# A change to a kernel

A Trainium2 kernel in raw Bass. Each change is traced through the code before it is run; then its result is given, and at the end why.

## The inputs

From the reference program:

~~~python
kernel_name = 'mk_gnn_ffn_d1_gnn_r32_45f451'
~~~

The reference program's inputs, by name, type and shape:

~~~text
x: float32 [3125, 256]
src: int32 [50000]
dst: int32 [50000]
edge_weight: float32 [50000]
L0_gnn_W1: float32 [256, 256]
L0_gnn_b1: float32 [256]
L0_gnn_W2: float32 [256, 256]
L0_gnn_b2: float32 [256]
L0_gnn_eps: float32 [1]
L0_gnn_offset: float32 [256]
L0_gnn_scale: float32 [256]
L0_ffn_Wr: float32 [256, 8]
L0_ffn_br: float32 [8]
L0_ffn_ln_g: float32 [8, 256]
L0_ffn_ln_b: float32 [8, 256]
L0_ffn_W1: float32 [8, 256, 1024]
L0_ffn_b1: float32 [8, 1024]
L0_ffn_W2: float32 [8, 1024, 256]
L0_ffn_b2: float32 [8, 256]
~~~

## The kernel

This version passes the check below. Parts that the changes do not touch are left out, as marked.

~~~python
from contextlib import ExitStack
import numpy as np
import concourse.bass as bass
from concourse import mybir
ALU = mybir.AluOpType
ACT = mybir.ActivationFunctionType
AX_X = mybir.AxisListType.X
F32 = mybir.dt.float32
F16 = mybir.dt.float16
BF16 = mybir.dt.bfloat16
I32 = mybir.dt.int32
U32 = mybir.dt.uint32
P = 128
def moe_gnn_program(nc, x, src, dst, edge_weight, gW1, gb1, gW2, gb2, geps, goffset, gscale,
                    Wr, br, ln_g, ln_b, W1, b1, W2, b2, sum_d):
    N, D = x.shape
    E = src.shape[0]
    NE, _, H = W1.shape
    KC, HC = D // P, H // P
    NT = (N + P - 1) // P
    LAST = N - (NT - 1) * P
    NB = NT
    EC = (E + P - 1) // P
    EFULL = E // P
    EREST = E - EFULL * P
    CH = (80, 104, 104, EC - 288)
    NCH = len(CH)
    HB = 8
# ... lines 29 to 37 left out
    SWB = 3
    LAG = 5
    SR = 2 * HB
# ... lines 41 to 45 left out
    XSCALE = 1024.0
    KTOP = 2
    LN_EPS, GNN_EPS = 1e-5, 1e-10
# ... lines 49 to 56 left out
    G = 5
# ... lines 58 to 61 left out
    with ExitStack() as ctx:
        def sb(name, shape, dt):
            return ctx.enter_context(nc.sbuf_tensor(name, shape, dt))
        def sem(name):
            return ctx.enter_context(nc.semaphore(name))
        bank = [ctx.enter_context(nc.psum_tensor(f"bank{i}", [P, 512], F32)) for i in range(8)]
        Wall = sb("Wall", [P, 2 * NE * WE], F16)
        RA = sb("RA", [P, (NT + 1) * D], F32)
        RB = sb("RB", [P, NT * D], F32)
# ... lines 71 to 79 left out
        x_in = f32view(Wall, w2f, NT * D).rearrange("p (t d) -> p t d", d=D)
        x_parts = f32view(Wall, w2f + NT * D, NT * D).bitcast(F16).rearrange("p (t d) -> p t d", d=2 * D)
# ... lines 82 to 143 left out
        after = f32view(Wall, at, P).bitcast(F16)[0:NB, :]
# ... lines 145 to 179 left out
        for q in range(2):
            for lst, n in ((xhi, D // 2), (xlo, D // 2), (hhi, H // 2), (hlo, H // 2)):
                lst.append(RA[:, at:at + n].bitcast(F16))
                at += n
            h32.append(RA[:, at:at + H])
            at += H
            ysb.append(RA[:, at:at + D])
# ... lines 187 to 197 left out
        iota_i = RA[:, 0:2 * P].bitcast(I32)
        iota_f = sb("iota_f", [P, P], F32)
        iota_h = sb("iota_h", [P, 256], F16)
# ... lines 201 to 221 left out
        lnt = sb("lnt", [P, 4, NT], F32)
        rstd = sb("rstd", [P, NT], F32)
        nmr = sb("nmr", [P, NT], F32)
# ... lines 225 to 227 left out
        stats = small[:, 0:NT * 6].rearrange("p (t s) -> p t s", s=6)
# ... lines 229 to 256 left out
        slot_hi = RA[:, 0:RC * 2 * FT].rearrange("p (c k n) -> p c k n", k=2, n=FT)
        SCH = RC // 5
        edges_in = sem("edges_in")
        x_group = [sem(f"x_group{g}") for g in range(NT // G)]
# ... lines 261 to 272 left out
        eps_in = sem("eps_in")
        w_peak = sem("w_peak")
        w_rows = sem("w_rows")
        w_tops = sem("w_tops")
        scale_ready = sem("scale_ready")
# ... lines 278 to 283 stand in the diff
        idx_back = sem("idx_back")
        idx_mm = sem("idx_mm")
        x1_cleared = sem("x1_cleared")
        x_early = sem("x_early")
        x_late = sem("x_late")
        stats_done = sem("stats_done")
        var_ready = sem("var_ready")
        root_done = sem("root_done")
# ... lines 292 to 296 left out
        dve_step = sem("dve_step")
        act_step = sem("act_step")
        pool_step = sem("pool_step")
        xl_done = sem("xl_done")
        eps_ready = sem("eps_ready")
        acc_set = sem("acc_set")
        acc_zeroed = sem("acc_zeroed")
# ... lines 304 to 321 left out
        agg_mm = sem("agg_mm")
# ... lines 323 to 372 left out
        def groups(c):
            return (CH[c] + RG - 1) // RG
        def group_cols(c, k):
            return range(k * RG, min((k + 1) * RG, CH[c]))
        def sort_tick(c, k):
            return 1 + k * (CH[c] - 22) // CH[c + 1]
        def records_tick(c):
            return sort_tick(c, CH[c + 1] - 1) + 3
        def rank_ticks(c):
            n, whole = groups(c), CH[c - 2] if c > 1 else CH[0] - HB + 5
# ... lines 383 to 405 left out
        def _(sp):
# ... lines 407 to 412 left out
            for g in range(NT // G):
                full = G - 1 if g == NT // G - 1 else G
                at = g * G * P
                sp.dma_start(x_in[:, G * g:G * g + full, :], x[at:at + full * P, :].rearrange("(t p) d -> p t d", p=P)
                             ).then_inc(x_group[g], 16)
            sp.dma_start(x_in[0:LAST, NT - 1, :], x[FULL:N, :]).then_inc(x_group[NT // G - 1], 16)
# ... lines 419 to 427 left out
            for g in range(NT // G):
                sp.wait_ge(xl_done, G * (g + 1))
# ... lines 430 to 433 left out
            sp.dma_start(xl_d[FULL:N, :], x_parts[0:LAST, NT - 1, :]).then_inc(xl_stored, 16)
# ... lines 435 to 462 left out
            for e, n in CONV_LOAD.items():
                if n == 1:
                    sp.wait_ge(recs_taken, NCH)
# ... lines 466 to 472 left out
            def store_rows(g, rows, dst_d, ready):
                sp.wait_ge(ready, G * (g + 1))
                last = g == NT // G - 1
                full = G - 1 if last else G
# ... lines 477 to 479 left out
                if last:
# ... lines 481 to 494 left out
        def _(pool):
            steps = [0]
            def link(ins):
                steps[0] += 1
                ins.then_inc(pool_step, 1)
                pool.wait_ge(pool_step, steps[0])
# ... lines 501 to 503 left out
            pool.nop().then_inc(const_done, 1)
            link(pool.memset(x_in[:, NT - 1, :], 0.0))
            pool.nop().then_inc(const_done, 1)
            link(pool.iota(iota_i[:, 0:256], [[1, 256]], base=0, channel_multiplier=0))
            link(pool.tensor_copy(iota_h[:, :], iota_i[:, 0:256]))
# ... lines 509 to 528 left out
            pool.nop().then_inc(const_done, 1)
# ... lines 530 to 538 left out
            link(pool.tensor_copy(own_h[0:NB, :], ident[0:NB, 0:NB]))
            link(pool.tensor_copy(own_h[32:N2, :], ident[32:N2, 32:N2]))
            pool.nop().then_inc(const_done, 1)
            link(pool.iota(iota_i[:, 0:2 * P], [[1, P], [0, 2]], base=P, channel_multiplier=0))
            link(pool.tensor_copy(rep, iota_i[:, 0:2 * P].rearrange("p (n c) -> p n c", c=2)))
# ... lines 544 to 556 stand in the diff
                for t in range(T0[c], T0[c] + CH[c]):
                    if t >= RING:
                        of = max(k for k in range(NCH) if T0[k] <= t - RING)
                        k = t - RING - T0[of]
                        pool.wait_ge(agg_mm, SB[of] + (SN[of] if k == CH[of] - 1 else k + NB))
# ... lines 562 to 579 left out
            for t in range(NT):
                pool.wait_ge(xn_coef, t // G + 1)
                pool.tensor_scalar(xn[:, t, :], x1[:, t, :], rstd[:, t:t + 1], nmr[:, t:t + 1],
# ... lines 583 to 608 left out
        def _(pe):
            mm = nc.tensor.matmul
            pe.nop().then_inc(ft_mm, 2)
            pe.nop().then_inc(up_mm, 4)
            pe.nop().then_inc(down_mm, 2)
# ... lines 614 to 617 left out
            def column_counts(c, k):
                pe.wait_ge(oh_built, sum(groups(j) for j in range(c)) + k + 1)
                for t in group_cols(c, k):
                    m = mm(ranks[0:NB, t:t + 1], e_oh[c % 2][:, :, t], one_h[:, 0:1], start=True, stop=True)
                m.then_inc(col_counts, 1)
            def starts_of_blocks(c):
                pe.wait_ge(totals_ready, c + 1)
                mm(ranks[0:NB, 160:161], above[0:NB, 0:NB], incl[:, CH[c] - 1:CH[c]], start=True, stop=True).then_inc(block_starts, 1)
            def ends_of_pairs(c):
                pe.wait_ge(pairs_ready, c + 1)
                mm(ranks[0:NB, 164:165], upto[0:NB, 0:NB], pairs_n, start=True, stop=True).then_inc(pair_ends, 1)
            def row_of_codes(c):
                pe.wait_ge(codes_ready, c + 1)
                mm(ranks[0:1, 192:192 + SN[c]], down_h, sel[:, 0:SN[c]], start=True, stop=True)
                mm(ranks[0:1, 320:320 + SN[c]], delta_h, sel[:, 0:SN[c]], start=True, stop=True)
                mm(ranks[0:SN[c], 450:451], sel[:, 0:SN[c]], delta_h, start=True, stop=True).then_inc(code_row, 1)
            def places(c, k):
# ... lines 635 to 641 left out
                mm(o, above_big[:, :], e_oh[c % 2][:, :, cols[0]:cols[-1] + 1], start=True, stop=False)
                mm(o, unit_h, spread_d[n % 3][:, :, 0:len(cols)], start=False, stop=True).then_inc(place_mm, 1)
# ... lines 644 to 657 left out
            def sort_step(c, k):
                n, s = T0[c] + k, (T0[c] + k) % SR
                if n % HB == 0:
                    pe.wait_ge(lanes_built, n // HB + 1)
# ... lines 662 to 664 left out
                mm(bank[0][:, 0:PAY * SN[c]], lo_hot[:, n // HB % 2, n % HB // 2, :, n % 2],
                   hi_word[:, s, 0:2 * SN[c]].bitcast(F16), start=k == 0, stop=k == CH[c] - 1).then_inc(sort_mm, 1)
# ... lines 667 to 669 left out
            def indices_by_tile(c):
                pe.wait_ge(idx_back, c + 1)
                mm(misc[:, P:P + CH[c]], idx_t[0:SN[c], :], tile_hot[c % 2][0:SN[c], 0:CH[c]], start=True, stop=True).then_inc(idx_mm, 1)
# ... lines 673 to 681 left out
            def agg_step(c, i):
# ... lines 683 to 687 left out
                if i < CH[c]:
                    t = T0[c] + i
                    pe.wait_ge(gathered[t % RING], 16 * (t // RING + 1))
                o = agg_out(n)
                high, low = (Sw[:, n // HB % SWB, k, n % HB // 2, :, n % 2] for k in range(2))
# ... lines 693 to 698 stand in the diff
                pe.wait_ge(staged[load % 2], 16 * (load // 2 + 1))
                if j:
                    pe.wait_ge(w_done, j)
                for hc in range(HC // 2):
                    for kc in range(KC):
                        w = kc * H + (HC // 2 * a + hc) * P
                        m = mm(misc[:, hc:hc + 1], stages[load % 2][:, w:w + P],
# ... lines 706 to 711 left out
            mm(misc[0:1, 0:P], w_max[:, 0:1], ident[:, :], start=True, stop=True).then_inc(w_rows, 1)
            ends_of_pairs(0)
            pe.wait_ge(w_tops, 1)
            mm(misc[:, 200:201], ones[0:1, :], w_top, start=True, stop=True).then_inc(scale_mm, 1)
# ... lines 716 to 722 left out
            for i in range(CH[0]):
                sort_step(0, i)
                if i >= HB:
                    rank_part(1, i - HB)
# ... lines 727 to 729 left out
            for c in range(NCH):
                k = 0
                for i in range(SN[c]):
                    agg_step(c, i)
                    if c + 1 < NCH:
                        while k < CH[c + 1] and sort_tick(c, min(k + LAG, CH[c + 1] - 1)) < i:
# ... lines 736 to 741 left out
                    if c + 2 < NCH:
                        rank_part(c + 2, i)
                    if c + 1 == NCH and i + 1 in CONV_AT:
# ... lines 745 to 747 left out
            for n in range(-2, NT + 2 * G + 3):
# ... lines 749 to 765 left out
                if 0 <= t < NT:
# ... lines 767 to 769 left out
                    for oc in range(KC):
                        for kc in range(KC):
                            m = mm(bank[2 + t % 2][:, oc * P:oc * P + P], gw1[:, kc, oc * P:oc * P + P],
# ... lines 773 to 775 left out
                if 0 <= t < NT:
# ... lines 777 to 779 left out
                    mm(bank[4][:, 0:D], one_b[:, :], gb2_rows, start=True, stop=False)
                    for kc in range(KC):
                        m = mm(bank[4][:, 0:D], h1T[t % 2][:, kc * P:kc * P + P], gw2[:, kc, :],
# ... lines 783 to 785 left out
                if 0 <= t < NT:
                    pe.wait_ge(r_out, t + 1)
                    for kc in range(KC):
                        m = mm(misc[:, t * NE:(t + 1) * NE], xT[t % 2][:, kc * P:kc * P + P], Wr_sb[:, kc, :],
# ... lines 790 to 792 left out
            mm(misc[:, 0:NE], above[:, :], cnt[:, 0:NE], start=True, stop=True)
            mm(misc[:, 32:32 + NE], ones[:, :], cnt[:, 0:NE], start=True, stop=True)
            mm(misc[0:NE, 64:65], cnt[:, 0:NE], ones[:, 0:1], start=True, stop=True).then_inc(counts_mm, 1)
            pe.wait_ge(room_ready, 1)
            mm(misc[0:NE, 96:97], upto[0:NE, 0:NE], room_f[0:NE, 32:33], start=True, stop=True).then_inc(ends_mm, 1)
            pe.wait_ge(past_ready, 1)
            mm(misc[0:1, 128:128 + FT], one_h32[0:NE, :], past[0:NE, 0:FT], start=True, stop=True).then_inc(table_mm, 1)
            for c in range(RC):
# ... lines 801 to 805 left out
                m = mm(bank[0][:, 0:2 * FT], slot_lo[:, c, :], slot_hi[:, c, :, :].rearrange("p k n -> p (k n)"),
# ... lines 807 to 817 left out
            def up(t, q, ex):
                e = pe.snap(ex * WE)
                pe.wait_ge(fx_split, 2 + t + 1)
                for hb in range(2):
                    pe.wait_ge(gelu_done, 2 * t + hb + 1)
                    for hc in range(HC // 2 * hb, HC // 2 * (hb + 1)):
                        o = bank[2 * q + hb][:, (hc % 4) * P:(hc % 4) * P + P]
                        for kc in range(KC):
                            w = [Wall[:, bass.ds(e + (part * KC + kc) * H + hc * P, P)] for part in range(2)]
                            xh, xo = xhi[q][:, kc * P:kc * P + P], xlo[q][:, kc * P:kc * P + P]
                            mm(o, w[0], xh, start=kc == 0, stop=False)
                            mm(o, w[0], xo, start=False, stop=False)
                            m = mm(o, w[1], xh, start=False, stop=kc == KC - 1)
                    m.then_inc(up_mm, 1)
            def down(t, q, ex):
# ... lines 833 to 835 left out
                for hc in range(HC):
                    w = Wall[:, bass.ds(ew2 + hc * 2 * D, 2 * D)]
                    hh, hl = hhi[q][:, hc * P:hc * P + P], hlo[q][:, hc * P:hc * P + P]
                    m = mm(bank[4 + q][:, 0:2 * D], hh, w, start=hc == 0, stop=hc == HC - 1)
                    if hc < HC - 1:
                        mm(bank[4 + q][:, 0:D], hl, Wall[:, bass.ds(ew2 + hc * 2 * D, D)], start=False, stop=False)
                    if hc == HC - 2:
                        last = hlo[q][:, (HC - 1) * P:HC * P]
                        mm(bank[4 + q][:, 0:D], last, Wall[:, bass.ds(ew2 + (HC - 1) * 2 * D, D)], start=False, stop=False)
# ... lines 845 to 862 left out
                down(t, q % 2, ex[q])
        @block.scalar
        def _(act):
            act.nop().then_inc(gelu_done, 4)
# ... lines 867 to 878 stand in the diff
            act.wait_ge(act_step, 1)
            act.activation(eps1[:, :], eps1[:, :], ACT.Copy, scale=w_scale[:, 0:1]).then_inc(eps_ready, 1)
            def words(n):
                act.wait_ge(steps_built, n // HB + 1)
                S = SN[max(c for c in range(NCH) if T0[c] <= n)]
                for k in range(2):
                    last = act.activation(hi_word[:, n % SR, k * S:(k + 1) * S], hi_hot[:, n // HB % 2, n % HB // 2, 0:S, n % 2],
                                          ACT.Copy, scale=pay[k][:, n:n + 1])
                last.then_inc(words_built, 1)
            def sw_low(n):
                act.wait_ge(sw_hi, n // HB + 1)
                high, low = (Sw[:, n // HB % SWB, k, n % HB // 2, :, n % 2] for k in range(2))
                act.activation(low, high, ACT.Copy,
# ... lines 892 to 900 stand in the diff
            for n in range(LEAD):
                sw_low(n)
            for c in range(NCH - 1):
                k = 0
                for i in range(SN[c]):
                    while k < CH[c + 1] and sort_tick(c, k) <= i:
# ... lines 907 to 910 left out
            def w1_high(e, a, load):
# ... lines 912 to 915 left out
                act.activation(Wall[:, e * WE + a * H:e * WE + (a + 1) * H], stages[load % 2][:, a * H:(a + 1) * H], ACT.Copy,
                               scale=biasT[:, 64 + KC * e + a:65 + KC * e + a]).then_inc(w_hi, 1)
            def w2_high(g, a):
                act.wait_ge(staged_late[late_stage(g)], 16 * late_staged(g))
                act.activation(w2_part(LATE[g], a, 0), w2_staged(g, a), ACT.Copy, scale=WSCALE).then_inc(w_hi, 1)
            act.wait_ge(g_scaled, 1)
            act.wait_ge(recs_taken, NCH)
# ... lines 923 to 936 left out
            for n in range(-2, NT + 2 * G + 3):
                t = n + 2
                if 0 <= t < NT:
# ... lines 940 to 942 left out
                    act.activation(aggT[t % 2], bank[t % 2][:, 0:D], ACT.Copy, scale=w_back[:, 0:1]).then_inc(t_out, 1)
                t = n - 2 * G - 3
                if 0 <= t < NT:
# ... lines 946 to 948 left out
                    act.activation(xT[t % 2], bank[5 + t % 2][:, 0:D], ACT.Copy).then_inc(r_out, 1)
                t = n + 1
                if 0 <= t < NT:
                    act.wait_ge(h1_mm, t + 1)
                    if t >= 2:
                        act.wait_ge(h2_mm, t - 1)
                    for oc in range(KC):
                        act.activation(h1T[t % 2][:, oc * P:oc * P + P], bank[2 + t % 2][:, oc * P:oc * P + P], ACT.Relu,
                                       bias=biasT[:, 96 + oc:97 + oc]).then_inc(h1_out, 1)
# ... lines 958 to 970 stand in the diff
            for c in range(RC // SCH):
                act.wait_ge(slot_hi_built, c + 1)
                for col in range(c * SCH, (c + 1) * SCH):
                    k, t = divmod(col, NT)
                    m = act.activation(slot_hi[:, col, 1, :], slot_hi[:, col, 1, :], ACT.Copy, scale=gate[:, k, t:t + 1])
# ... lines 976 to 981 left out
            def x_high(t, q):
                act.wait_ge(ft_mm, 2 + t + 1)
                act.wait_ge(up_mm, 2 * t + 2)
                act.activation(xhi[q], bank[6 + q][:, 0:D], ACT.Copy).then_inc(fx_hi, 1)
            def expert_word(group):
                return act.value_load(exp_tab[0:1, bass.ds(group, 1)], min_val=0, max_val=NE ** (XR + 1) - 1)
            def gelu(t, q, word, k):
                e = act.snap((word // NE ** k) % NE * HC)
                act.wait_ge(h_split, t + 1)
                for hb in range(2):
                    act.wait_ge(up_mm, 4 + 2 * t + hb + 1)
                    for hc in range(HC // 2 * hb, HC // 2 * (hb + 1)):
                        m = act.activation(h32[q][:, hc * P:hc * P + P], bank[2 * q + hb][:, (hc % 4) * P:(hc % 4) * P + P],
                                           ACT.Gelu, bias=b1T[:, bass.ds(e + hc, 1)], scale=1.0 / WSCALE)
                    m.then_inc(gelu_done, 1)
            def y_scale(t, q):
                act.wait_ge(y_out, 2 + t + 1)
                act.activation(ysb[q], ysb[q], ACT.Copy, scale=slot_gate[:, bass.ds(t, 1)]).then_inc(y_scaled, 1)
# ... lines 1000 to 1016 left out
        def _(dve):
            steps = [0]
            def link(ins):
                steps[0] += 1
                ins.then_inc(dve_step, 1)
                dve.wait_ge(dve_step, steps[0])
            dve.nop().then_inc(fx_split, 2)
            dve.nop().then_inc(h_split, 2)
            dve.nop().then_inc(y_out, 2)
            dve.nop().then_inc(y_free, 2)
# ... lines 1027 to 1031 left out
            def column_hots(c, k):
                cols = group_cols(c, k)
                n, c0 = len(cols), T0[c] + k * RG
                number = blk_rep[:, :, 0:n] if c else iota_h[:, 0:NB].rearrange("p (b a) -> p b a", a=1).to_broadcast([P, NB, n])
# ... lines 1036 to 1038 left out
            def totals(c):
                C = CH[c]
                dve.wait_ge(col_counts, sum(groups(j) for j in range(c + 1)))
                link(dve.tensor_tensor_scan(incl[:, 0:C], ones[0:NB, 0:C], ranks[0:NB, 0:C], 0.0, ALU.mult, ALU.add))
                dve.nop().then_inc(totals_ready, 1)
            def bases(c):
                C = CH[c]
                dve.wait_ge(block_starts, c + 1)
                link(dve.tensor_copy(rank_s, ranks[0:NB, 160:161]))
                link(dve.scalar_tensor_tensor(out=base[:, 0:C], in0=incl[:, 0:C], scalar=rank_s, in1=ranks[0:NB, 0:C],
                                              op0=ALU.add, op1=ALU.subtract))
# ... lines 1050 to 1056 left out
                link(dve.scalar_tensor_tensor(out=pairs_n, in0=last_n, scalar=1.0, in1=first_n, op0=ALU.add, op1=ALU.subtract))
                link(dve.tensor_tensor(pairs_n, pairs_n, some_n, ALU.mult))
                dve.nop().then_inc(pairs_ready, 1)
            def codes(c):
                C, S = CH[c], SN[c]
                dve.wait_ge(pair_ends, c + 1)
                link(dve.tensor_copy(ends_n, ranks[0:NB, 164:165]))
                link(dve.tensor_tensor(starts_n, ends_n, pairs_n, ALU.subtract))
                link(dve.tensor_tensor(delta_n, starts_n, first_n, ALU.subtract))
# ... lines 1066 to 1068 left out
                dve.tensor_scalar(after[:, 0:S], iota_h[0:NB, 0:S], starts_n, None, ALU.is_ge)
# ... lines 1070 to 1075 left out
                dve.nop().then_inc(codes_ready, 1)
            def step_table(c):
                C, S = CH[c], SN[c]
                h = slice(SB[c] // PACK, (SB[c] + S) // PACK)
                dve.wait_ge(code_row, c + 1)
                link(dve.tensor_scalar(blk_tab[:, SB[c]:SB[c] + S], ranks[0:1, 192:192 + S], -float(D), float(NB * D), ALU.mult, ALU.add))
                link(dve.scalar_tensor_tensor(out=row_t[:, 0:S], in0=ranks[0:1, 320:320 + S], scalar=-1.0, in1=iota_h[0:1, 0:S],
                                              op0=ALU.mult, op1=ALU.add))
                link(dve.tensor_tensor(tile_col[0:S, :], part_i[0:S, :], ranks[0:S, 450:451], ALU.subtract))
                link(dve.tensor_scalar(row_i[:, 0:S], row_t[:, 0:S], float(C - 1), float(T0[c]), ALU.min, ALU.add))
                link(dve.tensor_scalar(row_i[:, 0:S], row_i[:, 0:S], RING - 1, None, ALU.bitwise_and))
                link(dve.tensor_copy(row_t[:, 0:S], row_i[:, 0:S]))
                four = row_t[:, 0:S].rearrange("p (h k) -> p h k", k=PACK)
                for k in range(PACK - 2, -1, -1):
                    link(dve.scalar_tensor_tensor(out=slot_tab[:, h] if k == 0 else four[:, :, k], in0=four[:, :, k + 1],
                                                  scalar=float(RING), in1=four[:, :, k], op0=ALU.mult, op1=ALU.add))
                if c >= 2:
                    dve.wait_ge(idx_mm, c - 1)
                link(dve.tensor_scalar(tile_hot[c % 2][0:S, 0:C], iota_f[0:S, 0:C], tile_col[0:S, :], None, ALU.is_equal))
                dve.nop().then_inc(steps_ready, 1)
# ... lines 1096 to 1110 left out
            def lanes(c):
                C, c0 = CH[c], T0[c]
# ... lines 1113 to 1120 left out
            def rank_part(c, i):
# ... lines 1122 to 1131 left out
                if i == at["table"]:
                    step_table(c)
# ... lines 1134 to 1141 left out
            def moments(lo, hi):
                m0, v0, m1, v1 = (stats[:, lo:hi, k] for k in (1, 2, 4, 5))
                mean, dev, var = (lnt[:, k, lo:hi] for k in range(3))
                link(dve.tensor_tensor(mean, m0, m1, ALU.add))
                link(dve.tensor_tensor(dev, m0, m1, ALU.subtract))
                link(dve.tensor_tensor(var, v0, v1, ALU.add))
                link(dve.scalar_tensor_tensor(out=dev, in0=dev, scalar=0.25, in1=dev, op0=ALU.mult, op1=ALU.mult))
                link(dve.scalar_tensor_tensor(out=var, in0=var, scalar=1.0 / D, in1=dev, op0=ALU.mult, op1=ALU.add))
            def refine(r_, v_, tmp):
                link(dve.reciprocal(r_, r_))
                link(dve.tensor_tensor(tmp, r_, r_, ALU.mult))
                link(dve.scalar_tensor_tensor(out=tmp, in0=tmp, scalar=-0.5, in1=v_, op0=ALU.mult, op1=ALU.mult))
                link(dve.scalar_tensor_tensor(out=r_, in0=tmp, scalar=1.5, in1=r_, op0=ALU.add, op1=ALU.mult))
            def coefficients(nth, lo, hi):
                dve.wait_ge(root_done, nth)
                refine(rstd[:, lo:hi], lnt[:, 2, lo:hi], lnt[:, 1, lo:hi])
                link(dve.scalar_tensor_tensor(out=nmr[:, lo:hi], in0=lnt[:, 0, lo:hi], scalar=-0.5, in1=rstd[:, lo:hi],
                                              op0=ALU.mult, op1=ALU.mult))
# ... lines 1160 to 1167 left out
            def weight_halves(at):
                link(dve.tensor_scalar(w_s[:, at], ew[:, at], w_scale[:, 0:1], None, ALU.mult))
                link(dve.tensor_copy(pay_h[0][:, at, 0], w_s[:, at]))
                link(dve.tensor_tensor(pay_h[1][:, at, 0], w_s[:, at], pay_h[0][:, at, 0], ALU.subtract))
            head, rest = slice(0, CH[0]), slice(CH[0], EC)
# ... lines 1173 to 1176 left out
            dve.nop().then_inc(w_peak, 1)
# ... lines 1178 to 1181 left out
            dve.nop().then_inc(w_tops, 1)
# ... lines 1183 to 1190 left out
            link(dve.tensor_scalar(w_back[:, :].bitcast(I32), w_exp[:, 0:1], 23, None, ALU.logical_shift_left))
            dve.nop().then_inc(scale_ready, 1)
            dve.wait_ge(const_done, 4)
            codes(0)
# ... lines 1195 to 1223 stand in the diff
                h = (w + 1) // 2
                number = lambda rows: rep[:, 0:rows, :].rearrange("p (a n) c -> p a n c", a=1).to_broadcast([P, h, rows, 2])
                along = lambda a, rows: (a[:, n:n + 2 * h].rearrange("p (h a c) -> p h a c", a=1, c=2)
                                         .to_broadcast([P, h, rows, 2]))
                if j >= 2:
                    dve.wait_ge(sort_mm, n - HB)
                dve.tensor_tensor(hi_hot[:, s, 0:h, 0:SN[c], :], number(SN[c]), along(step_h, SN[c]), ALU.is_equal
                                  ).then_inc(steps_built, 1)
                dve.tensor_tensor(lo_hot[:, s, 0:h, :, :], number(P), along(lane_h, P), ALU.is_equal).then_inc(lanes_built, 1)
            def records(c):
                S, at = SN[c], slice(SB[c], SB[c] + SN[c])
                dve.wait_ge(sort_mm, T0[c] + CH[c])
                sorted_halves = bank[0][:, 0:PAY * S].rearrange("p (k n two) -> p k n two", k=2, two=2)
                node, high, index, low = (sorted_halves[:, k, :, 1 - h] for k in range(2) for h in range(2))
                if c:
                    dve.wait_ge(idx_turned, c)
                dve.tensor_copy(idx_s[:, 0:S], index)
                dve.tensor_copy(rec_w[:, at], high)
                dve.tensor_copy(rec_key[:, at], node)
                link(dve.tensor_copy(step_f[:, 0:S], low))
                dve.nop().then_inc(idx_out, 1)
                link(dve.scalar_tensor_tensor(out=rec_r[:, at], in0=rec_w[:, at], scalar=0.0, in1=rec_w[:, at],
                                              op0=ALU.is_equal, op1=ALU.add))
                link(dve.reciprocal(rec_r[:, at], rec_r[:, at]))
                link(dve.tensor_tensor(rec_r[:, at], rec_r[:, at], step_f[:, 0:S], ALU.mult))
            def indices_back(c):
                dve.wait_ge(idx_turned, c + 1)
                dve.wait_ge(steps_ready, c + 1)
                link(dve.tensor_copy(idx_t[0:SN[c], :], bank[7][0:SN[c], 0:P]))
                dve.nop().then_inc(idx_back, 1)
            def indices(c):
                C, c0 = CH[c], T0[c]
                dve.wait_ge(idx_mm, c + 1)
                link(dve.tensor_scalar(step_f[:, 0:C], bank[7][:, P:P + C], 0.0, -float(P), ALU.is_gt, ALU.mult))
# ... lines 1258 to 1285 stand in the diff
                along = lambda a: (a[:, n:n + HB].rearrange("p (h a c) -> p h a c", a=1, c=2)
                                   .to_broadcast([P, HB // 2, P, 2]))
                if j >= SWB:
                    dve.wait_ge(agg_mm, (j - SWB + 1) * HB)
                high = Sw[:, s, 0, :, :, :]
                link(dve.tensor_tensor(high, number, along(rec_key), ALU.is_equal))
                dve.tensor_tensor(high, high, along(rec_w), ALU.mult).then_inc(sw_hi, 1)
# ... lines 1293 to 1295 left out
            def agg_add(n, at):
# ... lines 1297 to 1300 left out
                a = (acc_odd if n % 2 else RA)[:, bass.ds(at, D)]
                dve.tensor_tensor(a, a, agg_out(n), ALU.add).then_inc(agg_added, 1)
            def w1_low(j):
                e, a = CONV[j]
                dve.wait_ge(w_hi, j + 1)
                dve.scalar_tensor_tensor(out=Wall[:, e * WE + (KC + a) * H:e * WE + (KC + a + 1) * H],
                                         in0=stages[CONV_LOAD[e] % 2][:, a * H:(a + 1) * H], scalar=biasT[:, 64 + KC * e + a:65 + KC * e + a],
                                         in1=Wall[:, e * WE + a * H:e * WE + (a + 1) * H],
                                         op0=ALU.mult, op1=ALU.subtract)
# ... lines 1310 to 1313 left out
            def w2_low(g, a):
                e = LATE[g]
                dve.wait_ge(w_hi, len(CONV) + 2 * g + a + 1)
                dve.scalar_tensor_tensor(out=w2_part(e, a, 1), in0=w2_staged(g, a), scalar=WSCALE, in1=w2_part(e, a, 0),
                                         op0=ALU.mult, op1=ALU.subtract).then_inc(w_done, 1)
            def late(j):
                w2_low(j // 2, j % 2)
            dve.wait_ge(acc_zeroed, 1)
# ... lines 1322 to 1324 left out
            for j in range(LEAD // HB):
                sw_batch(j)
            for c in range(NCH):
                k = 0
                for i in range(SN[c]):
                    if c + 2 < NCH:
                        rank_part(c + 2, i)
                    if c + 1 < NCH:
                        while k < CH[c + 1] and sort_tick(c, k) - 1 <= i:
                            sort_batch((T0[c + 1] + k) // HB, min(HB, CH[c + 1] - k))
                            k += HB
                        if i == records_tick(c):
                            records(c + 1)
                        if i == records_tick(c) + 2:
                            indices_back(c + 1)
                        if i == records_tick(c) + 4:
                            indices(c + 1)
                    at = rows_of(SB[c] + i)
                    if (SB[c] + i) % HB == 0 and SB[c] + i + LEAD < STEPS:
                        sw_batch((SB[c] + i + LEAD) // HB)
                    agg_add(SB[c] + i, at)
                    if c + 1 == NCH and i in CONV_AT:
                        w1_low(CONV_AT[i])
                if c == 0:
                    dve.wait_ge(gb2_in, 16)
                    for part in range(3):
                        link(dve.tensor_copy(gb2parts[:, part, :], gb2raw[:, :]))
                        if part < 2:
                            link(dve.tensor_tensor(gb2raw[:, :], gb2raw[:, :], gb2parts[:, part, :], ALU.subtract))
                    dve.nop().then_inc(gb2_ready, 1)
                    dve.wait_ge(bias_mm, 2)
                    link(dve.tensor_scalar(biasT[:, 64:80], biasT[:, 64:80], WSCALE, None, ALU.mult))
                    dve.nop().then_inc(g_scaled, 1)
            dve.wait_ge(agg_mm, STEPS)
# ... lines 1359 to 1372 stand in the diff
                    dve.scalar_tensor_tensor(out=h2[:, u, :], in0=h2[:, u, :], scalar=mean1[:, u:u + 1], in1=gsc_bc,
                                             op0=ALU.subtract, op1=ALU.mult).then_inc(centred, 1)
                if 0 <= u < NT:
                    dve.wait_ge(centred, u + 1)
                    dve.wait_ge(x_shift, u // G + 1)
                    dve.scalar_tensor_tensor(out=x1[:, u, :], in0=h2[:, u, :], scalar=rstd[:, u:u + 1], in1=x1[:, u, :],
# ... lines 1379 to 1381 left out
                    nstat += 1
                if n in LATE_AT:
                    late(LATE_AT[n])
                if n < NT:
                    dve.wait_ge(h2_relu, n + 1)
                    row_stats(h2, n)
                    nstat += 1
                if n % G == G - 1:
                    g = n // G
                    dve.wait_ge(stats_done, nstat)
                    moments(G * max(g - 1, 0), min(G * (g + 1), NT))
                    if g < NT // G:
                        w = slice(G * g, G * (g + 1))
                        link(dve.tensor_scalar(mean1[:, w], lnt[:, 0, w], 0.5, None, ALU.mult))
                        link(dve.tensor_scalar(lnt[:, 2, w], lnt[:, 2, w], GNN_EPS, None, ALU.add))
                    if g:
                        w = slice(G * (g - 1), G * g)
                        v_, u_ = lnt[:, 2, w], lnt[:, 3, w]
                        link(dve.tensor_scalar(u_, v_, LN_EPS, None, ALU.add))
                        link(dve.scalar_tensor_tensor(out=v_, in0=u_, scalar=LN_EPS, in1=v_, op0=ALU.mult, op1=ALU.add))
                        link(dve.reciprocal(u_, u_))
# ... lines 1403 to 1409 stand in the diff
                flat = oh.rearrange("p b t -> p (b t)")
                cflat = cum.rearrange("p b t -> p (b t)")
                link(dve.tensor_tensor_scan(cflat, one_h[:, 0:1].to_broadcast([P, B * T]), flat, 0.0, ALU.mult, ALU.add))
                link(dve.tensor_copy(cprev[:, 1:B], cum[:, 0:B - 1, T - 1]))
                link(dve.memset(cprev[:, 0:1], 0.0))
                link(dve.tensor_tensor(cnt[:, 0:B], cum[:, :, T - 1], cprev[:, 0:B], ALU.subtract))
                dve.nop().then_inc(counts_ready, 1)
                dve.wait_ge(counts_mm, nth)
# ... lines 1418 to 1424 left out
                link(dve.tensor_tensor(first[:, 0:B], first[:, 0:B], room_f[:, 0:B], ALU.subtract))
                link(dve.tensor_tensor(first[:, 0:B], first[:, 0:B], misc[:, 0:B], ALU.add))
                dve.nop().then_inc(room_ready, 1)
                link(dve.scalar_tensor_tensor(out=first[:, 0:B], in0=first[:, 0:B], scalar=-1.0, in1=cprev[:, 0:B],
                                              op0=ALU.add, op1=ALU.subtract))
# ... lines 1430 to 1434 left out
                dve.wait_ge(ends_mm, nth)
                link(dve.tensor_scalar(ends[0:B, :], misc[0:B, 96:97], 1.0 / P, None, ALU.mult))
                link(dve.tensor_scalar(past[0:B, 0:S], iota_h[0:B, 0:S], ends[0:B, 0:1], None, ALU.is_ge))
                dve.nop().then_inc(past_ready, 1)
                dve.wait_ge(table_mm, nth)
# ... lines 1440 to 1445 left out
            link(dve.tensor_tensor(lg, bank[7][:, 0:NT * NE].rearrange("p (t e) -> p t e", e=NE), bc_e(lnt[:, 1, :]), ALU.mult))
# ... lines 1447 to 1457 left out
            link(dve.tensor_tensor(r_e, topv[:, 1, :], topv[:, 0, :], ALU.subtract))
            dve.nop().then_inc(top_ready, 1)
# ... lines 1460 to 1464 left out
            dve.nop().then_inc(pos_ready, 1)
            link(dve.tensor_tensor(pos_hi, r_posf, pos_lo, ALU.subtract))
# ... lines 1467 to 1497 left out
            dve.nop().then_inc(slots_ready, 1)
            for j in range(2):
                late(2 * len(LATE) - 2 + j)
            def x_low(t, q):
                dve.wait_ge(fx_hi, t + 1)
                dve.wait_ge(up_mm, 2 * t + 2)
                dve.tensor_tensor(xlo[q], bank[6 + q][:, 0:D], xhi[q], ALU.subtract).then_inc(fx_split, 1)
            def h_parts(t, q):
# ... lines 1506 to 1509 left out
                dve.tensor_tensor(hlo[q], h32[q], hhi[q], ALU.subtract).then_inc(h_split, 1)
# ... lines 1511 to 1554 left out
~~~

## The check

Each version is built for the chip and then run in the instruction-level simulator with its race detector on. The run must end, and the outputs must be finite and agree with the reference within bounds. A version can fail by a data race, a semaphore race, a deadlock, NaN or inf, wrong values, a read of memory that it has not written, or a refusal by the build. The simulator fills memory that was never written with NaN and refuses most reads of bytes that still belong to an earlier tile.

## Change 1, to the kernel above

~~~diff
--- before.py
+++ after.py
@@ -278,6 +278,9 @@
         scale_mm = sem("scale_mm")
         hi_rows = sem("hi_rows")
         xl_rows = sem("xl_rows")
+        sums_done = sem("sums_done")
+        squares_done = sem("squares_done")
+        ln_ready = sem("ln_ready")
         sw_hi = sem("sw_hi")
         idx_out = sem("idx_out")
         idx_turned = sem("idx_turned")
@@ -544,13 +547,19 @@
             pool.memset(lane_h[:, EC:], 0.0)
             link(pool.memset(step_h[:, EC:], 0.0))
             pool.nop().then_inc(const_done, 1)
-            pool.memset(RA[:, :], 0.0).then_inc(acc_zeroed, 1)
             link(pool.tensor_copy(own_rep, own_h.rearrange("p (b a) -> p b a", a=1).to_broadcast([N2, NB, RG])))
             link(pool.tensor_copy(blk_rep, iota_h[:, 0:NB].rearrange("p (b a) -> p b a", a=1).to_broadcast([P, NB, RG])))
             pool.nop().then_inc(const_done, 1)
-            for t in range(NT):
-                pool.wait_ge(hi_rows, t + 1)
-                pool.tensor_tensor(x_parts[:, t, D:2 * D], x_in[:, t, :], x_parts[:, t, 0:D], ALU.subtract).then_inc(xl_done, 1)
+            for n in range(NT + 1):
+                if n < NT:
+                    pool.wait_ge(hi_rows, n + 1)
+                    pool.tensor_scalar(x_in[:, n, :], x_in[:, n, :], rstd[:, n:n + 1], nmr[:, n:n + 1], ALU.mult, ALU.add
+                                       ).then_inc(xl_rows, 1)
+                if n:
+                    pool.wait_ge(xl_rows, n)
+                    pool.tensor_tensor(x_parts[:, n - 1, D:2 * D], x_in[:, n - 1, :], x_parts[:, n - 1, 0:D], ALU.subtract
+                                       ).then_inc(xl_done, 1)
+            pool.memset(RA[:, :], 0.0).then_inc(acc_zeroed, 1)
             pool.wait_ge(xl_stored, 16 * (NT // G + 1))
             for c in range(NCH):
                 pool.wait_ge(recs_taken, c + 1)
@@ -693,6 +702,9 @@
                 mm(o, high, ring[:, bass.ds(at, D)], start=True, stop=False)
                 mm(o, low, ring[:, bass.ds(at, D)], start=False, stop=False)
                 mm(o, high, ring[:, bass.ds(at + D, D)], start=False, stop=True).then_inc(agg_mm, 1)
+                if c >= NCH - 2:
+                    mm(bank[4][:, 0:D], iota_h[:, 0:P], rep_rows, start=True, stop=True)
+            rep_rows = iota_h[:, 0:D]
             def ln_b_product(j):
                 e, a = CONV[j]
                 load = CONV_LOAD[e]
@@ -867,12 +879,23 @@
             def root(nth, lo, hi):
                 act.wait_ge(var_ready, nth)
                 act.activation(rstd[:, lo:hi], lnt[:, 2, lo:hi], ACT.Sqrt).then_inc(root_done, 1)
-            def rows_high(lo, hi):
-                for t in range(lo, hi):
-                    act.wait_ge(xl_rows, t + 1)
-                    act.activation(x_parts[:, t, 0:D], x_in[:, t, :], ACT.Copy).then_inc(hi_rows, 1)
-            root(1, 0, 2 * G)
-            rows_high(0, 2 * G)
+            passed = lambda t: x_parts[:, t, 0:D].bitcast(BF16)
+            for t in range(NT):
+                if t % G == 0:
+                    act.wait_ge(x_group[t // G], 32 if t // G == NT // G - 1 else 16)
+                last = act.activation(passed(t), x_in[:, t, :], ACT.Copy, accum_out=lnt[:, 3, t:t + 1])
+            last.then_inc(sums_done, 1)
+            act.wait_ge(sums_done, 1)
+            act.activation(lnt[:, 0, :], lnt[:, 3, :], ACT.Copy, scale=-1.0 / D).then_inc(sums_done, 1)
+            act.wait_ge(sums_done, 2)
+            for t in range(NT):
+                last = act.activation(passed(t), x_in[:, t, :], ACT.Square, bias=lnt[:, 0, t:t + 1], accum_out=lnt[:, 1, t:t + 1])
+            last.then_inc(squares_done, 1)
+            root(1, 0, NT)
+            act.wait_ge(ln_ready, 1)
+            for t in range(NT):
+                act.activation(x_parts[:, t, 0:D], x_in[:, t, :], ACT.Identity, scale=rstd[:, t:t + 1], bias=nmr[:, t:t + 1]
+                               ).then_inc(hi_rows, 1)
             act.wait_ge(eps_in, 16)
             act.wait_ge(scale_ready, 1)
             act.activation(eps1[:, :], eps1[:, :], ACT.Copy, bias=1.0).then_inc(act_step, 1)
@@ -892,9 +915,6 @@
                                scale=rec_r[:, n:n + 1]).then_inc(sw_built, 1)
             for n in range(CH[0]):
                 words(n)
-                if n == HB - 1:
-                    root(2, 2 * G, NT)
-                    rows_high(2 * G, NT)
                 if n == SR:
                     act.wait_ge(bias_mm, 1)
                     act.activation(biasT[:, :], bank[7][:, 0:P], ACT.Copy).then_inc(bias_mm, 1)
@@ -958,13 +978,13 @@
                 t = n
                 if t > 0 and t % G == 0 and t <= NT + G:
                     g = t // G - 1
-                    root(3 + g, G * max(g - 1, 0), min(G * (g + 1), NT))
+                    root(2 + g, G * max(g - 1, 0), min(G * (g + 1), NT))
                 if 0 <= t < NT:
                     act.wait_ge(h2_mm, t + 1)
                     act.activation(h2[:, t, :], bank[4][:, 0:D], ACT.Relu).then_inc(h2_relu, 1)
                 if n in LATE_AT:
                     late(LATE_AT[n])
-            act.wait_ge(var_ready, 4 + NT // G)
+            act.wait_ge(var_ready, 3 + NT // G)
             act.activation(lnt[:, 1, :], lnt[:, 3, :], ACT.Sqrt).then_inc(root_done, 1)
             act.wait_ge(top_ready, 1)
             act.activation(gate[:, 1, :], r_e, ACT.Exp).then_inc(exp_done, 1)
@@ -1195,29 +1215,25 @@
             for k in range(min(groups(0), 3)):
                 spread(0, k)
             weight_halves(head)
-            def row_moments(h, lo, hi):
-                for t in range(lo, hi):
-                    if t % G == 0:
-                        dve.wait_ge(x_group[t // G], 32 if t // G == NT // G - 1 else 16)
-                    dve.bn_stats(stats[:, t, :], x_in[:, t, :]).then_inc(stats_done, 1)
-                dve.wait_ge(stats_done, hi)
-                moments(lo, hi)
-                link(dve.tensor_scalar(lnt[:, 2, lo:hi], lnt[:, 2, lo:hi], LN_EPS, None, ALU.add))
+            def variances():
+                dve.wait_ge(squares_done, 1)
+                link(dve.tensor_scalar(lnt[:, 2, :], lnt[:, 1, :], 1.0 / D, LN_EPS, ALU.mult, ALU.add))
                 dve.nop().then_inc(var_ready, 1)
-            row_moments(0, 0, 2 * G)
-            step_table(0)
+            def scale_and_shift():
+                dve.wait_ge(root_done, 1)
+                refine(rstd[:, :], lnt[:, 2, :], lnt[:, 1, :])
+                link(dve.tensor_scalar(rstd[:, :], rstd[:, :], XSCALE, None, ALU.mult))
+                link(dve.tensor_tensor(nmr[:, :], lnt[:, 0, :], rstd[:, :], ALU.mult))
+                dve.nop().then_inc(ln_ready, 1)
             for k in range(groups(0)):
                 if k >= 3:
                     spread(0, k)
                 take_places(0, k)
+                if k == 1:
+                    variances()
+                if k == 2:
+                    scale_and_shift()
             lanes(0)
-            def normalised(nth, lo, hi):
-                coefficients(nth, lo, hi)
-                link(dve.tensor_scalar(rstd[:, lo:hi], rstd[:, lo:hi], XSCALE, None, ALU.mult))
-                link(dve.tensor_scalar(nmr[:, lo:hi], nmr[:, lo:hi], XSCALE, None, ALU.mult))
-                for t in range(lo, hi):
-                    dve.tensor_scalar(x_in[:, t, :], x_in[:, t, :], rstd[:, t:t + 1], nmr[:, t:t + 1], ALU.mult, ALU.add
-                                      ).then_inc(xl_rows, 1)
             def sort_batch(j, w):
                 n, s = j * HB, j % 2
                 c = max(k for k in range(NCH) if T0[k] <= n)
@@ -1258,28 +1274,28 @@
                 link(dve.scalar_tensor_tensor(out=rec_i[:, c0:c0 + C], in0=bank[7][:, P:P + C], scalar=float(KOFF), in1=step_f[:, 0:C],
                                               op0=ALU.add, op1=ALU.add))
                 dve.nop().then_inc(recs_taken, 1)
-            normalised(1, 0, 2 * G)
             dve.wait_ge(const_done, 5)
+            sort_batch(0, HB)
             for n in range(CH[0]):
+                if n % HB == 0 and n + HB < CH[0]:
+                    sort_batch(n // HB + 1, HB)
+                if n == 0:
+                    step_table(0)
                 if n == HB:
-                    row_moments(1, 2 * G, NT)
                     node_and_index(rest)
-                    normalised(2, 2 * G, NT)
                     weight_halves(rest)
                     dve.nop().then_inc(payload_set, 1)
                     dve.wait_ge(const_done, 6)
                 if n >= HB:
                     rank_part(1, n - HB)
-                if n % HB == 0:
-                    sort_batch(n // HB, HB)
+            records(0)
+            indices_back(0)
+            indices(0)
             dve.wait_ge(xl_done, NT)
             dve.wait_ge(eps_ready, 1)
             for g in range(NT // G):
                 rows = slice(G * g, G * (g + 1))
                 dve.tensor_scalar(x_in[:, rows, :], x_in[:, rows, :], eps1[:, 0:1], None, ALU.mult).then_inc(acc_set, 1)
-            records(0)
-            indices_back(0)
-            indices(0)
             def sw_batch(j):
                 n, s = j * HB, j % SWB
                 number = rep.rearrange("p (a n) c -> p a n c", a=1).to_broadcast([P, HB // 2, P, 2])
@@ -1359,14 +1375,14 @@
             link(dve.memset(x1[:, NT - 1, :], 0.0))
             dve.nop().then_inc(x1_cleared, 1)
             dve.wait_ge(mlp_in, 80)
-            nstat = NT
+            nstat = 0
             def row_stats(rows, t):
                 dve.bn_stats(stats[:, t, :], rows[:, t, :]).then_inc(stats_done, 1)
             for n in range(NT + G + 1):
                 u = n - G
                 if n > 0 and n % G == 0:
                     g = n // G - 1
-                    coefficients(3 + g, G * max(g - 1, 0), min(G * (g + 1), NT))
+                    coefficients(2 + g, G * max(g - 1, 0), min(G * (g + 1), NT))
                     if g:
                         dve.nop().then_inc(xn_coef, 1)
                 if 0 <= u < NT:
@@ -1403,7 +1419,7 @@
                         link(dve.tensor_tensor(u_, u_, v_, ALU.mult))
                     dve.nop().then_inc(var_ready, 1)
             dve.nop().then_inc(var_ready, 1)
-            dve.wait_ge(root_done, 4 + NT // G)
+            dve.wait_ge(root_done, 3 + NT // G)
             refine(lnt[:, 1, :], lnt[:, 3, :], lnt[:, 2, :])
             link(dve.tensor_tensor(lnt[:, 1, :], lnt[:, 1, :], lnt[:, 3, :], ALU.mult))
             def place(nth, B, T, oh, cum, work, S, pos, table, misc=bank[7]):
~~~

### Trace

1. Hunks, in order.
 - Three semaphores are added: `sums_done`, `squares_done`, `ln_ready`.
 - Pool: the `RA` memset moves below the row loop. That loop now writes `x_in` normalised (`xl_rows`), then the low half one tile behind (`xl_done`).
 - PE: `agg_step` gains a matmul into `bank[4][:, 0:D]` for `c >= NCH - 2`.
 - ACT: sums and squares through `accum_out` into `lnt` rows 3 and 1, minus the mean into row 0, one `root(1, 0, NT)`, then Identity into `x_parts`. The second root inside the `words` loop goes.
 - ACT later: root indices and the last `var_ready` drop by one.
 - DVE: `row_moments` and `normalised` give way to `variances` and `scale_and_shift`. `step_table(0)` moves later, sort batches run one ahead, and `records(0)`, `indices_back(0)`, `indices(0)` precede `acc_set`.
 - DVE later: `nstat = 0`, and the `coefficients` index and final `root_done` drop by one.

2. Memset of `RA`. Could it now wipe something live? `iota_i` lies in `RA`, and its printed readers on Pool are all inside `link`. `own_rep` and `blk_rep` used to be written right behind an unlinked memset. Had they lain in `RA`, the passing version would have had two unordered writes, so they lie elsewhere. The accumulator's consumer still has `dve.wait_ge(acc_zeroed, 1)` before the aggregation loop. That closes it.

3. ACT statistics, first trips. At t = 0 ACT waits `x_group[0]` at 16, and at the last group 32, the full count of the two DMAs. `passed(t)` is a 16-bit to 16-bit bitcast of D contiguous elements, and `BF16` is defined at the top. Each accumulator lands in its own fp32 `lnt[:, 3, t]`. ACT is strict FIFO, but a same-engine read needs a completion wait: `last.then_inc(sums_done, 1)` then `wait_ge(sums_done, 1)` supplies it, and the wait at 2 covers the bias read of `lnt[:, 0, :]`. The same waits separate the two writes of `passed(t)`.

4. Is the accumulator rounded to bf16? The Trainium skill's activation tables page says fp32 results are added, so the discarded bf16 output does not enter the sum. Square with bias -mean gives sum (x-mean)^2. `variances` multiplies by 1/D and adds `LN_EPS`, matching what the moments gave.

5. Scale arithmetic. `refine` starts from sqrt(var) in `rstd`, takes `lnt[:, 1, :]` as scratch, and its squares were already consumed. After `XSCALE`, `nmr = (-mean) * rstd`. The old form used the sum of two half means times -0.5, the same value. `ln_ready` follows linked steps. All operands are SBUF [P,1] or [P,NT] fp32 and legal for ACT, DVE and Pool.

6. Rows. ACT at t reads `x_in` and writes the high half, then `hi_rows`. Pool at n = 0 waits 1, overwrites `x_in[:, 0]`, `xl_rows` = 1. At n = 1 it waits `hi_rows` 2, writes tile 1, waits `xl_rows` 1, subtracts tile 0. At n = NT only the subtraction of NT-1 runs, after `xl_rows` NT. ACT fuses and Pool may round differently, but the low half is Pool's value minus the stored high half, so the pair still represents Pool's value. Pool's reads of `rstd` and `nmr` are ordered through `ln_ready` and `hi_rows`. The Q7 hazard is covered by the wait. Padding rows were zeroed before and give finite results.

7. Does early ACT writing into `x_parts` hit another user of those Wall bytes? The allocation lines are left out, so no conflict can be shown.

8. Counts. `biasT[:, 64:80]` covers KC*NE = 16 columns, consistent with D = 256 and a 512-column `bank[4 + q][:, 0:2 * D]`. With NT = 20 as an example, `var_ready` gets 1 + 5 (n = 4, 9, 14, 19, 24) + 1 = 7 = 3 + NT // G. Roots are 1, then 2 to 6, then the last, making `root_done` 7. `coefficients(2 + g)` waits 2 to 6. `stats_done` now starts at zero when `nstat` does. All agree, with no stray increments.

9. Sort batches one ahead. At n = 0, batch 1 has no wait. At n = 8, batch 2 waits `sort_mm` 8, which frees slot 0. At n = 64, batch 9 waits 64; at n = 72, 80 < 80 is false, so batches 0 to 9 exist once each. Can this deadlock? At n = 16 the wait is 16, and PE must finish `sort_step(0, 15)`, having passed `rank_part(1, 6)`. DVE has already issued rank parts 0 to 7. In general DVE has done n-9 and PE needs n-10. ACT's `words(15)` needs `steps_built` 2, present. The tick table itself is hidden. `hi_word` has 16 slots, and a batch is built only after the batch two before was consumed, so reuse holds.

10. `variances` at k = 1 and `scale_and_shift` at k = 2 need at least three groups. `NB * RG` in one 512-column bank with NB = 25 gives RG at most 20, hence at least four groups for 80. ACT's chain up to `squares_done` waits only on DMAs and its own `sums_done`, so no cycle.

11. `step_table(0)` moved: can PE overwrite `ranks` first? After batch 1, PE may reach `rank_part(1, 0)`, but `column_counts` waits `oh_built` beyond groups(0), incremented by DVE's `column_hots` after `step_table(0)` in program order. `row_of_codes(1)` waits `codes_ready` 2, later still. Place outputs for k < 2 could already run beside the old reading, so they lie in another bank. `indices_back(0)` still finds `steps_ready` 1.

12. `records(0)` earlier: it waits `sort_mm` 80, and PE needs nothing from `acc_set` in the printed lines. Pool can start gathers only after `xl_stored`, and its printed waits never included `acc_set`. The scaling of `x_in` still waits `xl_done` NT and `eps_ready`.

13. The additional matmul: operands are `iota_h[:, 0:128]` and 256 columns of a [P,256] fp16 tensor, written long before. Output is 256 fp32 in one bank. Who else touches bank 4 then? Rank work runs only for c + 2 < 4, thus c = 0 and 1, while the matmul starts at c = 2. Its first issue follows `gathered` waits, which stem from `recs_taken` 3 at tick 85 + 4 = 89 of chunk 1, with DVE close behind through the aggregation output ring. The definition of `agg_out` is hidden. MLP use of bank 4 starts on the same PE with `start=True`, and ACT reads it after `h2_mm`. Nothing printed conflicts.

14. Weighing: no certain fault appears. Remaining risk sits in hidden aliases of `x_parts`, bank 4's other users, and the rank ticks. The riskiest new access is Pool's in-place write of `x_in`, closed by `pool.wait_ge(hi_rows, n + 1)`. The forecast is a pass.

Verdict before the run: it passes the check (chance of passing: 77 in 100).

### Result

The version passed the check. It also gave the right result on a Trainium2 chip.

## Why change 1 passed

A near version failed with a data race:

~~~text
RaceCondition: Single-core race (core 0)
WRITE(RB) without proper synchronization with prior op READ(RB) which is PE instruction #1482, but this WRITE is only synchronized with PE instructions through #1481.
Prior Instruction I-9152 :  PE Matmult out=[dt.float32@bank4_set:[[512, 128], [1, 256]]] in=[dt.float16@iota_h_set:[[256, 128], [1, 256]], dt.float16@RB_set+11521:[[12800, 128], [2, 128]]] start_tensor_calc=True stop_tensor_calc=True tile_size=(128, 128) tile_position=(0, 0) 
[cut]
~~~

From that version to this one (the hunks that bear on the fault; 13 others are left out):

~~~diff
--- before.py
+++ after.py
@@ -695,5 +704,5 @@
                 mm(o, high, ring[:, bass.ds(at + D, D)], start=False, stop=True).then_inc(agg_mm, 1)
                 if c >= NCH - 2:
-                    mm(bank[4][:, 0:D], high, rep_rows, start=True, stop=True)
+                    mm(bank[4][:, 0:D], iota_h[:, 0:P], rep_rows, start=True, stop=True)
             rep_rows = iota_h[:, 0:D]
             def ln_b_product(j):
~~~

The easiest place to break is the matmul added after the counted one in `agg_step`. The third product ends with `.then_inc(agg_mm, 1)`; the added product follows it and increments nothing. `sw_batch(j)` rewrites `Sw` slot `j % SWB` after `dve.wait_ge(agg_mm, (j - SWB + 1) * HB)`. That wait covers the counted products up to step (j - SWB + 1) * HB - 1. When this step lies in the last two chunks (`c >= NCH - 2`), it does not cover the added product that trails it.

The near version had `mm(bank[4][:, 0:D], high, rep_rows, ...)`, and `high` is a view of `Sw`. Its message shows PE writing `bank4` from `iota_h` and a stride-2 fp16 read of `RB`, which fits `high`. The later `RB` write was ordered only through PE #1481, while the reader is #1482. The writer is not named; likely it is the first comparison in `sw_batch`.

This version reads `iota_h[:, 0:P]` and `rep_rows = iota_h[:, 0:D]`. No printed line rewrites `iota_h` after Pool's setup copy, so the uncounted product leaves no recycled slot in use. The deciding rule, that a wait covers PE only up to the incrementing instruction, comes from the message and the code. The reordered normalisation holds through `sums_done`, `squares_done`, `ln_ready`, `hi_rows` and `xl_rows`.

The trace in hindsight. The forecast was right. Step 13 decided the riskiest edit: operands "written long before". It did not say that the product follows the `agg_mm` increment, nor ask whether its operands are rewritten later, which is the near version's fault. Step 14 ranked Pool's in-place write higher. Steps 2 and 11 placed hidden buffers by relying on the earlier version's pass; steps 7, 9 and 13 rested on left-out lines (`Wall` aliases, rank ticks, `agg_out`). The pass settles these for the simulator, and the right chip result agrees. Step 8's NT = 20 was only an example: the message's row length 12800 in fp16 with D = 256 gives NT = 25, and the counts still agree (`var_ready` 1 + 6 + 1 = 8 = 3 + 5).

To carry over. When a matmul is added behind the one that carries the semaphore increment, check whether any of its operands lies in a buffer that another engine recycles on that semaphore; the wait does not cover the added read.
